# A change to a kernel

A Trainium2 kernel in raw Bass. Each change is traced through the code before it is run; then its result is given, and at the end why.

## The inputs

From the reference program:

~~~python
kernel_name = 'mk_adaln_d1_jaxref_r4_df1b01'
~~~

The reference program's inputs, by name, type and shape:

~~~text
L0_attn_x: float32 [4, 2048, 512]
L0_attn_Wqkv: float32 [1536, 512]
L0_attn_bqkv: float32 [1536]
L0_attn_Wo: float32 [512, 512]
L0_attn_bo: float32 [512]
L0_ffn_gate_weight: float32 [128, 512]
L0_ffn_gate_up_proj: float32 [48, 384, 512]
L0_ffn_down_proj: float32 [48, 512, 192]
L0_ffn_old_to_new: int32 [128]
L0_c: float32 [4, 512]
L0_wmod: float32 [512, 3072]
~~~

## The kernel

This version passes the check below. Parts that the changes do not touch are left out, as marked.

~~~python
from contextlib import ExitStack
import numpy as np
import concourse.bass as bass
from concourse import mybir
F32 = mybir.dt.float32
F32R = mybir.dt.float32r
BF16 = mybir.dt.bfloat16
I32 = mybir.dt.int32
ALU = mybir.AluOpType
ACT = mybir.ActivationFunctionType
AX = mybir.AxisListType
P = 128
NB, T, C, H, HD = 4, 2048, 512, 16, 32
KT = C // P
CH = 512
NCH = T // CH
TPC = CH // P
NT = T // P
GH = P // HD
NG = H // GH
NTOK = NB * T
NOLD, NEW, TOPK = 128, 48, 8
CAP, INTER = 192, 192
HALF = CAP // 2
GATE = C + NEW
ROW = GATE + C
NROW = NTOK + CAP
EPS = 1e-5
SCALE = float(HD) ** -0.5
NEG = -1e30
FLOOR = -104.0
TURN, HELD = 8, 4
# ... lines 33 to 39 left out
ONE = 1
# ... lines 41 to 44 left out
    k[:, K_NEG + 384:K_NEG + 512] = np.where(p[None, :] > p[:, None], NEG, 0.0)
    k[:, K_U:K_U + P] = p[:, None] < p[None, :]
    k[:, K_ONE:K_ONE + P] = 1.0
    k[:, K_I48:K_I48 + NEW] = np.arange(NEW)
    k[:, K_B16:K_B16 + 16] = np.arange(16)
    k[:, K_P1] = p + 1
    k[:, K_BD:K_BD + 8] = p[:, None] % 8 == np.arange(8)[None, :]
    k[:, K_DUM:K_DUM + 16] = NTOK + 1 + (16 * (p[:, None] // 8) + np.arange(16)[None, :]) % CAP
    k[:, K_T4:K_T4 + TPC] = np.arange(TPC)
    k[:, K_MT:K_MT + P] = NEG
    k[:, K_MT + P:K_MT + 2 * P] = np.where(p[:, None] > p[None, :], NEG, 0.0)
    k[:, K_MH:K_MH + TPC] = -0.5
    return k
def rope_tables():
    d = np.arange(HD // 2, dtype=np.float32)
    theta = np.power(np.float32(10000.0), (-np.power(np.float32(2.0), d) / np.float32(HD)).astype(np.float32)).astype(np.float32)
    pos = np.arange(1, T + 1, dtype=np.float32)
    ang = (theta[:, None] * pos[None, :]).astype(np.float32)
    cos = np.cos(ang).astype(np.float32)
    sin = np.sin(ang).astype(np.float32)
    return (np.tile(np.concatenate([cos, cos]), (GH, 1)),
            np.tile(np.concatenate([-sin, sin]), (GH, 1)))
def plan():
    return [(qb, c, min(CH, (qb + 1) * P - c * CH)) for qb in range(NT) for c in range(qb // TPC + 1)]
TILES = plan()
NTILE = len(TILES)
# ... lines 71 to 78 stand in the diff
def stacked(i):
    return len(range(i, H, NBUF))
def extent(j, k):
    r = max(k - TPC * j, 0)
    first = 0 if (j, k) == (0, 1) else r * P
    return first, (r + 1) * P - first if k >= TPC * j else 0
def tile_at(j, k):
    return 2 * j * (j + 1) + k
FIRST_ROUND = [min(r for r in range(NR) if ROUNDS[r][0] == j) for j in range(NCH)]
LAST_ROUND = [max(r for r in range(NR) if ROUNDS[r][0] == j) for j in range(NCH)]
LAST_USE = {(j, i): r for r, (j, ks) in enumerate(ROUNDS) for i in range(len(ks))}
N_SUM = sum(len(ks) - 1 for _, ks in ROUNDS)
SUMS = [sum(len(ks) - 1 for _, ks in ROUNDS[:r + 1]) for r in range(NR)]
ROUND_OF = {tile_at(j, k): r for r, (j, ks) in enumerate(ROUNDS) for k in ks}
def front():
    def tiles(j):
        return [("max", 0, i) for i in range(NTILE) if TILES[i][0] // TPC == j]
    def parts(j, ct):
        return [("turn", j, ct), ("upper", j, ct), ("lower", j, ct)]
    spread = [[] for _ in range(NCK)]
    spread[3] = tiles(0)
    spread[6], spread[7] = tiles(1)[:4], tiles(1)[4:]
    spread[8] = [("most", 0, 0)]
    spread[9] = [("row", 0, 0), ("negated", 0, 0)]
    for i, step in enumerate(tiles(2)):
        spread[10 + i // 3].append(step)
    spread[14], spread[15] = tiles(3)[:4], tiles(3)[4:8]
    for j in range(NCH - 1):
        spread[NG * j].append(("stat", j + 1))
        spread[NG * j + 1].append(("xhat", j + 1))
        for ct in range(KT):
            spread[NG * j + 2] += parts(j + 1, ct)
    out = []
    for n in range(NCK):
        j, g = divmod(n, NG)
        maxima = [step for step in spread[n] if step[0] == "max"]
        out += [("proj", n, 0)] + maxima[0:1]
        if n:
            out += [("sum", n - 1), ("high", n - 1), ("split", n - 1)]
        out += [("proj", n, 1), ("shuffle", n), ("mul", n, 0), ("mul", n, 1)] + maxima[1:2]
        out += [("vproj", j, g)] + maxima[2:] + [step for step in spread[n] if step[0] != "max"]
# ... lines 120 to 132 stand in the diff
    beside[2].append(("most", 0, 1))
    beside[3] += [("row", 0, 1), ("negated", 0, 1)]
    for hh in range(1, H):
        late = 0 if hh > 1 else FIRST_TILES_FROM
        at, span = NR * (hh - 1) + late, NR - late
        for i in range(NTILE):
            beside[at + i * span // NTILE].append(("max", hh, i))
            if i in (FIRST_HALF - 1, NTILE - 1):
                half, n = int(i >= FIRST_HALF), at + i * span // NTILE
                beside[n + 1].append(("most", hh, half))
                beside[n + 2].insert(0, ("row", hh, half))
                negated[n + 2] = ("negated", hh, half)
    for n, step in negated.items():
        beside[n].insert(2, step)
# ... lines 147 to 153 stand in the diff
            elif hh % GH == GH - 1 and hh < H - 1:
                closing[n + 3].append(("join", hh // GH, j))
                for i in range(TPC):
                    closing[n + 3 + i // 2].append(("inverse", hh // GH, j, i))
                closing[n + 5].append(("scale", hh // GH, j))
    last = NR * (H - 1)
    for i, t in enumerate(OUT_AT):
        closing[last + t].append(("out", *divmod(i, TPC)))
        if i == TPC - 1:
            closing[last + t].append(("moments",))
    closing[last + NR].append(("normed",))
    closing[NR * (H - 3)].append(("fold",))
# ... lines 166 to 187 stand in the diff
    return 16 * sum(3 if m % NCH == 0 else 4 for m in range(nn % 2, nn + 1, 2))
STEPS = front() + stream()
USES = [step for step in STEPS if step[0] in ("max", "row")]
EMPTIED = {step: n + 1 for n, step in enumerate(step for step in STEPS if step[0] in ("max", "vproj"))}
FIRST = [step for step in STEPS if step[0] in ("turn", "proj", "vproj")]
N_USE, N_ROW, N_DVE, N_FIRST, N_V = len(USES), 2 * H, len(EMPTIED), len(FIRST), NT
N_QT = N_FIRST - N_V
NFB = 5
def taken_by(step):
    return [use for use in FIRST if use[0] != "vproj"].index(step) + 1
def routing():
    out = [("join", NG - 1, NCH - 1)]
    for j in range(NCH):
        more = j + 1 < NCH
        if j and more:
            out += [("out", j + 1, 0), ("out", j + 1, 1)]
        out += [("turn", j, ct) for ct in range(KT)] + [("logit", j)]
        if j:
            out.append(("slot", j - 1))
        else:
            out += [("inverse", NG - 1, NCH - 1, i) for i in range(TPC)] + [("scale", NG - 1, NCH - 1), ("widen", 2)]
        out.append(("gate", j))
        if j and more:
            out += [("out", j + 1, 2), ("out", j + 1, 3)]
        if more:
            out.append(("stat", j + 1))
        if j == 0:
            out.append(("widen", 3))
        out += [("back", j, t) for t in range(TPC)] + [("old", j, 0), ("old", j, 1)]
        if j == NCH - 1:
            out.append(("lead_stat", j))
        out.append(("new", j))
        if j == NCH - 1:
            out.append(("lead_xhat", j))
        if more:
            out.append(("norm", j + 1))
        out.append(("place", j))
# ... lines 225 to 229 left out
def copied(n):
    return sum(step[0] != "place" for step in TURNED[:n])
class Chain:
# ... lines 233 to 242 left out
    def end(self):
        assert self.k == self.per, self.k
def adaln_block(nc, x, wqkv, bqk, bv, wo, bo, cT, wmod, gwT, o2n_col, o2n_row, wgu, wdn, cos, sin, kst, out):
    with ExitStack() as ctx:
        sems = []
        def sem(name, bumped=True):
            s = ctx.enter_context(nc.semaphore(name))
            if bumped:
                sems.append(s)
# ... lines 252 to 254 left out
        modd = dram("modd", [NB, 6 * C])
# ... lines 256 to 261 left out
        at = [0]
        def place(name, shape, dt):
            size = int(np.prod(shape[1:])) * (2 if dt == BF16 else 4)
            t = nc.alloc_sbuf_tensor_at(name, shape, dt, offset=BASE + at[0])
            at[0] += (size + 63) // 64 * 64
            return t
# ... lines 268 to 274 left out
        onesv = place("onesv", [P, HD], F32)
# ... lines 276 to 289 left out
        mx = place("mx", [P, NT], F32)
        mT = place("mT", [NT // 2, 2, P], F32R)
        OD_AT = at[0]
        od = place("od", [P, 2, CH], F32)
        den = place("den", [P, T], F32)
        OT_AT = at[0]
        ot = place("ot", [P, T], F32)
        FRONT_AT = at[0]
        hTu = place("hTu", [P, 2, KT, CH], F32R)
        st0 = place("st0", [P, 4, CH], F32R)
        vst0 = place("vst0", [P, TPC, NG * P], F32)
        xin1 = place("xin1", [P, TPC, C], F32)
        bvg = place("bvg", [P, NG * P], F32)
        C_END = at[0]
        cs = place("cs", [P, 2, 2, CH], F32)
        W_AT = at[0]
        W = place("W", [P, 2, KT, 3, NG * P], F32R)
        W_END, at[0] = at[0], W_AT + 4 * KT * 3 * NG * P
        Wraw = place("Wraw", [P, KT, 3, NG * P], F32)
        assert at[0] == W_END
        bqg = place("bqg", [P, NG, 2], F32)
        stA = place("stA", [P, TPC, 6], F32)
        mvA = place("mvA", [P, TPC, 2], F32)
        rsA = place("rsA", [P, TPC], F32)
        XIN_AT = at[0]
        xin = [place("xin0", [P, TPC, C], F32), xin1]
# ... lines 316 to 336 stand in the diff
        qs = place("qs", [P, 2, CH], F32)
        t1 = place("t1", [P, 2, 2, CH], F32)
        assert at[0] <= FRONT_AT
        at[0] = QK_END - 8 * T
        hTl = place("hTl", [P, 2, KT, CH], F32R)
        at[0] = QK_END - 8 * T
        hraw = place("hraw", [P, 2, KT, CH], F32)
        assert at[0] <= QK_END
        at[0] = V_END - 4 * NT * P
        st = [st0, place("st1", [P, 4, CH], F32R)]
        assert at[0] <= V_END
        at[0] = PHASE
        csT = place("csT", [P, KT, NB], F32)
        ce = place("ce", [P, KT, NB], F32)
        wm = place("wm", [P, KT, 6 * C], F32)
        mods = place("mods", [NB, 6 * C], F32)
        sgn = place("sgn", [NB, C], F32)
        oc = place("oc", [P, 1], I32)
        ocf = place("ocf", [P, 1], F32)
        orow = place("orow", [P, NOLD], I32)
        kset = place("kset", [P, NK - KEPT], F32)
        zrow = place("zrow", [HALF, ROW], F32)
        assert at[0] <= FRONT_AT
        at[0] = FRONT_AT
        wot = place("wot", [P, KT, C], F32)
        gwt = place("gwt", [P, KT, NOLD], F32)
        rows = place("rows", [P, 2, C], F32)
        otc = place("otc", [P, 2, NG - 1, CH], F32)
# ... lines 365 to 373 stand in the diff
        rep = place("rep", [P, TPC, NOLD], F32)
        msk = place("msk", [P, TPC, NOLD], F32)
        gT = place("gT", [P, TPC, P], F32)
        mTb = place("mTb", [P, TPC, P], BF16)
        Aoh = place("Aoh", [P, TPC, 6, 16, 8], BF16)
        gN = place("gN", [P, TPC, NEW], F32)
        mN = place("mN", [P, TPC, NEW], BF16)
        posi = place("posi", [P, TPC, NEW], I32)
        hi = place("hi", [P, TPC, NEW], I32)
        lo = place("lo", [P, TPC, NEW], I32)
        POS_AT = at[0]
        pos = place("pos", [P, TPC, NEW], F32)
        at[0] = POS_AT
        hib = place("hib", [P, TPC, NEW], BF16)
        lob = place("lob", [P, TPC, NEW], BF16)
        assert at[0] <= OT_AT
# ... lines 390 to 396 stand in the diff
        nmC = place("nmC", [P, TPC], F32)
        lmx = place("lmx", [P, TPC], F32)
        top = place("top", [P, TPC, 8], F32)
        gs = place("gs", [P, TPC], F32)
        at[0] = PHASE
        Rd = place("Rd", [P, 6, 2, 16, 8], F32)
        slot = place("slot", [P, 6, 2, 16], F32)
        tok1 = place("tok1", [P, 6, 16], F32)
        emp = place("emp", [P, 6, 16], F32)
        sidx = place("sidx", [P, 6, 16], I32)
        it = place("it", [HALF, TURN, 2], I32)
        X = place("X", [HALF, HELD, 2, ROW], F32)
        Wg = place("Wg", [P, HELD, KT, 2 * INTER], F32)
        Wd = place("Wd", [HALF, HELD, 2, C], F32)
        XT = place("XT", [P, 2, 2, 2, CAP], F32)
        e1 = place("e1", [HALF, 2, 2, CAP], F32)
        hb = place("hb", [HALF, 2, 2, CAP], F32)
        wv = place("wv", [HALF, 2, 2], F32)
        z = place("z", [HALF, HELD, 2, C], F32)
        PS = ctx.enter_context(nc.psum_tensor("PS", [P, 8, 512], F32))
        S1 = [PS[:, 0], PS[:, 1], PS[:, 2]]
        S2 = [PS[:, 3], PS[:, 4], PS[:, 5]]
        O = [PS[:, 6], PS[:, 7]]
        FB = [PS[:, 3 + i] for i in range(NFB)]
        ident = K[:, K_ID:K_ID + P]
        consts_in = sem("consts_in")
# ... lines 423 to 458 left out
        rope_mul = sem("rope_mul")
# ... lines 460 to 465 left out
        qk_in = [[sem("qk_in%d%d" % (i, j)) for j in range(NCH)] for i in range(NBUF)]
# ... lines 467 to 472 left out
        exp_done = sem("exp_done")
        pv_done = sem("pv_done")
# ... lines 475 to 487 left out
        y_ps = sem("y_ps")
        y_used = sem("y_used")
# ... lines 490 to 547 left out
        def wait_apart(eng, sem, value):
            eng.wait_ge(sem, value if sem in (scat, *xg_in) else ONE + value)
# ... lines 550 to 556 left out
        def _(sp):
# ... lines 558 to 565 left out
            def load_tables(j):
                for i, of in enumerate((cos, sin)):
                    sp.dma_start(cs[:, j % 2, i], of[:, j * CH:(j + 1) * CH]).then_inc(cs_in[j % 2], 16)
# ... lines 569 to 576 left out
            for f in range(2):
                rows_of = slice(NTOK + f * HALF, NTOK + (f + 1) * HALF)
                sp.dma_start(table[rows_of, :], zrow[:, :]).then_inc(mod_out, 16)
                sp.dma_start(out[rows_of, :], zrow[:, 0:C]).then_inc(mod_out, 16)
# ... lines 581 to 583 left out
            for b in batches(sp):
# ... lines 585 to 589 left out
                def stack(hh, j, parts):
                    cols = slice(j * CH, (j + 1) * CH)
                    for blk, pair in enumerate((parts[:, 0::2], parts[:, 1:3], parts[:, 0::3])):
                        sp.dma_start(QKB[hh % NBUF][blk * HD:(blk + 1) * HD, :, cols].bitcast(F32), pair).then_inc(qk_in[hh % NBUF][j], 16)
                def store_parts(n):
                    j, g = divmod(n, NG)
                    wait_apart(sp, q_lo, NCK * b + n + 1)
                    if g == 0:
                        stack(0, j, st[n % 2][0:HD].bitcast(F32))
# ... lines 599 to 604 left out
                def load_values(g):
                    if g >= 2:
                        wait_apart(sp, pv_done, NV * b + NR * GH * (g - 1))
                    sp.dma_start(V[:, g % 2], vd[b, :, :, g * P:(g + 1) * P]).then_inc(v_in[g % 2], 16)
                def move(hh, j):
                    nn = NCH * hh + j
                    own, cols = slice(hh % GH * HD, (hh % GH + 1) * HD), slice(j * CH, (j + 1) * CH)
                    if hh % GH == 0:
                        wait_apart(sp, ot_out[j], 16 * ((NG - 1) * b + hh // GH))
                    wait_apart(sp, o_free, NCH * H * b + nn + 1)
                    for slot_of, whole in enumerate((ot, o1, o2, den)):
                        if j or slot_of != 2:
                            sp.dma_start(whole[own, cols], od[slot_of * HD:(slot_of + 1) * HD, nn % 2]).then_inc(o_moved[nn % 2], 16)
                def max_row(hh, half):
                    wait_apart(sp, mt_ready, 2 * (H * b + hh) + half + 1)
                    sp.dma_start(QKB[hh % NBUF][3 * HD:3 * HD + 1, 0, half * (T // 2):(half + 1) * (T // 2)].bitcast(F32),
                                 mT[:, half].bitcast(F32)).then_inc(mrow_in[half], 16)
                def output_weights():
                    sp.dma_start(wot[:, :, :], wo).then_inc(rows_in, 16)
                    sp.dma_start(gwt[:, :, :], gwT).then_inc(rows_in, 16)
                    sp.dma_start(rows[:, 0], modd[b, GA * C:(GA + 1) * C].partition_broadcast(P)).then_inc(rows_in, 16)
# ... lines 626 to 637 left out
                def store_tokens(j):
                    ci = NCH * b + j
                    wait_apart(sp, y_used, TPC * (ci + 1))
                    sp.dma_start(out[bass.ds(ci * CH, CH), :].rearrange("(t p) c -> p t c", p=P), x1[:, j % 2]).then_inc(x1_out[j % 2], 16)
                for n in range(NCK):
                    j, g = divmod(n, NG)
                    if g == 1 and j + 2 < NCH:
                        load_input(j + 2)
                    if g == 1 and 0 < j < NCH - 1:
                        wait_apart(sp, rope_mul, 2 * (NCK * b + NG * j))
# ... lines 648 to 654 left out
                for i in range(2):
                    wait_apart(sp, st_out[i], 16 * (NCK // 2) * (b + 1))
                    wait_apart(sp, v_out[i], 32 * (NCH // 2) * (b + 1))
                def load_stack(hh):
                    g, h = divmod(hh, GH)
                    for j in range(NCH):
                        stack(hh, j, qkd[b, g, h * HD:(h + 1) * HD, :, j * CH:(j + 1) * CH])
                for hh in range(1, H + 1):
                    g, h = divmod(hh, GH)
                    if hh >= 2:
                        wait_apart(sp, s2_ready, NPT_B * b + NTILE * (hh - 1))
                    if hh == 1:
                        load_stack(1)
                    if hh + 1 < H:
# ... lines 669 to 673 left out
                    if hh == H - 1:
# ... lines 675 to 680 left out
                    sp.dma_start(table[bass.ds(at, P), GATE:ROW], modd[b, GB * C:(GB + 1) * C].partition_broadcast(P)).then_inc(gb_out, 16)
# ... lines 682 to 684 left out
                    if hh < H:
# ... lines 686 to 696 left out
                move(H - 1, NCH - 1)
                meet(sp, 2 * b + 2)
                def store_rows(j):
                    ci = NCH * b + j
                    wait_apart(sp, u_act, copied(N_TURNED) * b + copied(TURNED.index(("back", j, TPC - 1)) + 1))
                    sp.dma_start(table[bass.ds(ci * CH, CH), 0:C].rearrange("(t p) c -> p t c", p=P), h2[:, :, :]).then_inc(h2_out, 16)
                    wait_apart(sp, n_sb, ci + 1)
                    sp.dma_start(table[bass.ds(ci * CH, CH), C:GATE].rearrange("(t p) c -> p t c", p=P), gN[:, :, :]).then_inc(g_out, 16)
# ... lines 705 to 726 left out
            def list_of(ee, u):
                here = idxd[bass.ds(ee * (256 * TURN), 256 * TURN)].rearrange("(a e b) -> e a b", e=8, b=16)[u, 0:CAP // 16]
                for f in range(2):
                    own = slice(f * HALF // 16, (f + 1) * HALF // 16)
                    sp.dma_start(it[:, u, f:f + 1], here[own].rearrange("a (b o) -> a b o", o=1),
# ... lines 732 to 737 left out
            wait_apart(sp, gb_out, 16 * NB * H)
# ... lines 739 to 750 left out
        def _(pool):
# ... lines 752 to 767 left out
            for b in batches(pool):
                meet(pool, 2 * b + 1)
                nc.gpsimd.memset(QKB[0][3 * HD:3 * HD + 1, 1, :].bitcast(F32), 1.0).then_inc(ones_set, 1)
                wait_apart(pool, ones_set, 4 * b + 1)
                nc.gpsimd.memset(part[:, :, :], -3e38).then_inc(ones_set, 1)
                def widen(j):
# ... lines 774 to 778 left out
                    nc.gpsimd.tensor_tensor(xc[:, j % 2], xc[:, j % 2], rows[:, 1:2].broadcast_to([P, TPC, C]), ALU.add).then_inc(xg_ready, 1)
                def join(g, j):
                    nn = NCH * (GH * g + GH - 1) + j
                    cols = slice(j * CH, (j + 1) * CH)
                    pool.wait_ge(o_moved[nn % 2], ONE + moved(NCH * H - 2 + nn % 2) * b + moved(nn))
# ... lines 784 to 787 left out
                def scale(g, j):
                    cols = slice(j * CH, (j + 1) * CH)
                    pool.wait_ge(joined, ONE + N_JOIN * (NG * b + g) + 2 * j + 1)
                    pool.wait_ge(den_inv, ONE + TPC * (NCK * b + NCH * g + j + 1))
# ... lines 792 to 795 left out
                for step in STEPS:
# ... lines 797 to 801 left out
                    elif kind == "second":
                        for i in range(2):
                            wait_apart(pool, st_out[i], 16 * (NCK // 2) * (b + 1))
                        wait_apart(pool, valued, N_V * (b + 1))
                        wait_apart(pool, rope_mul, 2 * NCK * (b + 1))
                        wait_apart(pool, v_out[1], 32 * (NCH // 2) * (b + 1))
                        for i in range(1, NBUF):
                            nc.gpsimd.memset(QKB[i][3 * HD:3 * HD + 1, 1, :].bitcast(F32), 1.0).then_inc(ones_set, 1)
                        wait_apart(pool, ones_set, 4 * b + 4)
                    elif kind == "mul":
                        _, n, i = step
                        j = n // NG
                        chunk = NCK * b + n
                        table_of = cs[:, j % 2, i:i + 1].broadcast_to([P, 2, CH])
                        if n % NG == 0 and i == 0:
                            pool.wait_ge(cs_in[j % 2], ONE + 32 * (NCH // 2 * b + j // 2 + 1))
                        if i == 0:
                            pool.wait_ge(f_act, ONE + N_QT * b + taken_by(("proj", n, 1)))
                            if n >= 2:
                                pool.wait_ge(q_lo, ONE + chunk - 1)
                            nc.gpsimd.tensor_tensor(t1[:, n % 2], qraw[:, n % 2], table_of, ALU.mult).then_inc(rope_mul, 1)
                        else:
                            pool.wait_ge(q_shuf, ONE + chunk + 1)
                            nc.gpsimd.tensor_tensor(qs[:, :, :], qs[:, :, :], table_of, ALU.mult).then_inc(rope_mul, 1)
                    elif kind == "fold":
                        pool.wait_ge(rows_in, ONE + 64 * (b + 1))
                        nc.gpsimd.tensor_tensor(rows[:, 1], rows[:, 0], rows[:, 1], ALU.mult).then_inc(gabo, 1)
                        for k in range(KT):
                            nc.gpsimd.tensor_tensor(wot[:, k], wot[:, k], rows[:, 0], ALU.mult).then_inc(wo_gated, 1)
                    elif kind == "widen":
                        widen(step[1])
                    elif kind == "plus":
                        _, hh, r = step
                        j, ks = ROUNDS[r]
                        at = NR * hh + r
# ... lines 837 to 846 stand in the diff
                    elif kind == "join":
                        join(*step[1:])
                    elif kind == "scale":
                        scale(*step[1:])
                    elif kind == "moments":
                        spread_of(0)
                meet(pool, 2 * b + 2)
                for step in ROUTING:
                    if step[0] == "stat":
                        spread_of(step[1])
                    elif step[0] == "widen":
                        widen(step[1])
                    elif step[0] == "lead_stat" and not last_batch(b):
                        power(b + 1, 0)
                    elif step[0] == "lead" and not last_batch(b):
                        for ct in range(KT):
                            lower(b + 1, 0, ct)
                    elif step[0] == "join":
                        join(*step[1:])
                    elif step[0] == "scale":
                        scale(*step[1:])
            meet(pool, 2 * NB + 1)
            def gather(ee, u):
                wait_apart(pool, it_in[u], 32 * (ee + 1))
                k = u % HELD
                for f in range(2):
# ... lines 873 to 889 left out
        def _(act):
            act.wait_ge(consts_in, ONE + 96)
            nc.scalar.activation(ce[:, :, :], csT[:, :, :], ACT.Exp, scale=-1.0).then_inc(silu_e, 1)
# ... lines 893 to 896 left out
            def lead_parts(b):
                act.wait_ge(modb_set, ONE + b + 1)
                for ct in range(KT):
                    act.wait_ge(turned, ONE + KT * NCH * b + ct + 1)
                    nc.scalar.activation(hraw[:, 0, ct], PS[:, ct % 2], ACT.Identity,
                                         bias=modb[:, ct:ct + 1], scale=modb[:, KT + ct:KT + ct + 1]).then_inc(led, 1)
# ... lines 903 to 905 left out
            for b in batches(act):
                meet(act, 2 * b + 1)
                def norm(j):
# ... lines 909 to 911 left out
                    for t in range(TPC):
                        nc.scalar.activation(xn[:, t, :], x1[:, j % 2, t, :], ACT.Identity, bias=nmC[:, t:t + 1], scale=rsC[:, t:t + 1]).then_inc(xn_ready, 1)
                n0 = 0
                for step in STEPS:
                    kind = step[0]
                    if kind == "turn":
                        _, j, ct = step
                        act.wait_ge(turned, ONE + KT * NCH * b + KT * j + ct + 1)
                        nc.scalar.activation(hraw[:, j % 2, ct], FB[n0 % NFB], ACT.Identity,
                                             bias=modb[:, ct:ct + 1], scale=modb[:, KT + ct:KT + ct + 1]).then_inc(f_act, 1)
                        n0 += 1
                    elif kind == "upper":
                        _, j, ct = step
                        act.wait_ge(f_act, ONE + N_QT * b + taken_by(("turn", j, ct)))
                        nc.scalar.activation(hTu[:, j % 2, ct], hraw[:, j % 2, ct], ACT.Copy).then_inc(h_upper, 1)
                    elif kind == "proj":
                        _, n, i = step
                        act.wait_ge(projected, ONE + 2 * NCK * b + 2 * n + i + 1)
                        if n:
                            act.wait_ge(rope_mul, ONE + 2 * (NCK * b + n - 1))
                        nc.scalar.activation(qraw[:, n % 2, i], FB[n0 % NFB], ACT.Identity, bias=bqg[:, n % NG, i:i + 1]).then_inc(f_act, 1)
                        n0 += 1
                    elif kind == "vproj":
                        n0 += 1
                    elif kind == "high":
                        n = step[1]
                        j, g = divmod(n, NG)
                        act.wait_ge(rope_add, ONE + NCK * b + n + 1)
                        act.wait_ge(st_out[n % 2], ONE + 16 * (NCK // 2 * b + n // 2))
                        if g == 2:
                            act.wait_ge(qk_in[0][j], ONE + 48 * (stacked(0) * b + 1))
                        nc.scalar.activation(st[n % 2][:, 0::2], t1[:, n % 2], ACT.Copy).then_inc(q_hi, 1)
                    elif kind == "copy":
                        _, hh, j = step
                        nn = NCH * hh + j
                        act.wait_ge(pv_done, ONE + NV * b + NR * hh + LAST_ROUND[j] + 1)
                        if nn >= 2:
                            act.wait_ge(o_moved[nn % 2], ONE + moved(NCH * H - 2 + nn % 2) * b + moved(nn - 2))
                        if nn == 0:
                            act.wait_ge(q_lo, ONE + NCK * (b + 1))
                        nc.scalar.activation(od[:, nn % 2], O[j % 2], ACT.Copy).then_inc(o_free, 1)
                    elif kind == "score":
                        _, hh, r, k = step
                        j = ROUNDS[r][0]
                        t = NTILE * hh + tile_at(j, k)
# ... lines 957 to 968 stand in the diff
                n = 0
                for step in ROUTING:
                    kind, j = step[:2]
                    ci = NCH * b + j
                    if kind == "norm":
                        norm(j)
                    elif kind == "turn":
                        ct = step[2]
                        if ct == 0:
                            act.wait_ge(l_ps, ONE + ci)
                        wait_apart(act, u_ready, N_TURNED * b + n + 1)
                        nc.scalar.activation(h2T[:, ct, :], PS[:, 2 + n % 2], ACT.Identity, bias=modb[:, 2 * KT + ct:2 * KT + ct + 1],
                                             scale=modb[:, 3 * KT + ct:3 * KT + ct + 1]).then_inc(u_act, 1)
                        n += 1
                    elif kind == "back":
                        t = step[2]
                        act.wait_ge(u_ready, ONE + N_TURNED * b + n + 1)
                        if t == 0:
                            act.wait_ge(h2_out, ONE + 16 * ci)
                        nc.scalar.activation(h2[:, t, :], PS[:, 2 + n % 2], ACT.Copy).then_inc(u_act, 1)
                        n += 1
                    elif kind == "old":
                        act.wait_ge(u_ready, ONE + N_TURNED * b + n + 1)
                        if j == 0:
                            act.wait_ge(ot_ready[NCH - 1], ONE + NG * (b + 1))
# ... lines 994 to 1000 left out
                    elif kind == "gate":
                        act.wait_ge(key_ready, ONE + ci + 1)
                        nc.scalar.activation(ex[:, :, :], key[:, :, :], ACT.Exp).then_inc(ex_ready, 1)
# ... lines 1004 to 1009 left out
            def exp_gate(ee, u):
# ... lines 1011 to 1013 left out
                nc.scalar.activation(e1[:, u % 2], gate_up_banks(u)[0], ACT.Exp, scale=-1.0).then_inc(e_ready, 1)
# ... lines 1015 to 1024 left out
        def _(pe):
            mm = nc.tensor.matmul
            pe.wait_ge(cs_ready, ONE + 1)
            for m in range(6):
                for k in range(KT):
                    last = mm(PS[0:NB, m], csT[:, k, :], wm[:, k, m * C:(m + 1) * C], start=k == 0, stop=k == KT - 1)
                last.then_inc(mod_ps, 1)
            pe.wait_ge(mod_done, ONE + 1)
            for i in range(4 * KT):
                m, ct = (SA, CA1, SB, CB1)[i // KT], i % KT
                last = nc.tensor.transpose(PS[:, 6, i * NB:(i + 1) * NB], mods[:, m * C + ct * P:m * C + (ct + 1) * P], K[0:NB, K_ID:K_ID + NB])
# ... lines 1036 to 1045 left out
            for b in batches(pe):
                meet(pe, 2 * b + 1)
                def rows_out(j, t):
# ... lines 1049 to 1055 left out
                    for k in range(KT):
                        rows_of = otc[:, j % 2, k, t * P:(t + 1) * P] if k < NG - 1 else ot[:, j * CH + t * P:j * CH + (t + 1) * P]
                        last = mm(PS[:, t % 2], rows_of, wot[:, k, :], start=k == 0, stop=k == KT - 1)
                    last.then_inc(y_ps, 1)
                n0, n1 = 0, 0
                for step in STEPS:
# ... lines 1062 to 1080 left out
                    if kind == "turn":
                        _, j, ct = step
# ... lines 1083 to 1086 left out
                    elif kind == "proj":
                        _, n, i = step
                        j, g = divmod(n, NG)
# ... lines 1090 to 1094 left out
                        for k in range(KT):
                            for w, h in TERMS:
                                last = mm(bank, W[:, w, k, i, g * P:(g + 1) * P], (hTu, hTl)[h][:, j % 2, k],
                                          start=(k, w, h) == (0, *TERMS[0]), stop=(k, w, h) == (KT - 1, *TERMS[-1]))
                        last.then_inc(projected, 1)
                    elif kind == "vproj":
                        _, j, t = step
                        for k in range(KT):
                            for w, h in TERMS:
                                last = mm(bank, (hTu, hTl)[h][:, j % 2, k, t * P:(t + 1) * P], W[:, w, k, 2],
                                          start=(k, w, h) == (0, *TERMS[0]), stop=(k, w, h) == (KT - 1, *TERMS[-1]))
                        last.then_inc(valued, 1)
                    elif kind == "max":
                        _, hh, i = step
                        qb, c, w = TILES[i]
                        if qb % TPC == 0 and c == 0:
                            pe.wait_ge(qk_in[hh % NBUF][qb // TPC], ONE + 48 * (stacked(hh % NBUF) * b + hh // NBUF + 1))
                        mm(s1[:, 0:w], QKB[hh % NBUF][0:3 * HD, 0, qb * P:(qb + 1) * P], QKB[hh % NBUF][0:3 * HD, 1, c * CH:c * CH + w],
                           start=True, stop=True).then_inc(s1_ready, 1)
                    elif kind == "row":
                        _, hh, half = step
                        pe.wait_ge(max_all, ONE + 2 * (H * b + hh) + half + 1)
                        nc.tensor.transpose(s1[0:NT // 2, 0:P], mx[:, half * (NT // 2):(half + 1) * (NT // 2)], ident).then_inc(s1_ready, 1)
                    elif kind == "score":
                        _, hh, r, k = step
                        j = ROUNDS[r][0]
                        if k == 0 and j % 2 == 0:
                            pe.wait_ge(mrow_in[j // 2], ONE + 16 * (H * b + hh + 1))
                            if hh == 1:
                                wait_apart(pe, ones_set, 4 * b + 4)
                            if hh == 0:
                                wait_apart(pe, ones_set, 4 * b + 2)
                                pe.wait_ge(f_act, ONE + N_QT * (b + 1))
                                pe.wait_ge(s1_dve, ONE + N_DVE * b + EMPTIED["vproj", NCH - 1, TPC - 1])
                        t = NTILE * hh + tile_at(j, k)
                        first, masked = extent(j, k)
                        if t >= NS2:
                            pe.wait_ge(exp_done, ONE + NPT_B * b + t - NS2 + 1)
                        last = mm(S2[t % NS2][:, first:CH], QKB[hh % NBUF][0:3 * HD + 1, 1, k * P:(k + 1) * P],
                                  QKB[hh % NBUF][0:3 * HD + 1, 0, j * CH + first:(j + 1) * CH], start=True, stop=masked == 0)
                        if masked:
                            last = mm(S2[t % NS2][:, first:first + masked], idbf[:, :], mtbf[:, 2 * P - masked:2 * P], start=False, stop=True)
                        last.then_inc(s2_ready, 1)
                    elif kind == "value":
                        _, hh, r = step
                        j, ks = ROUNDS[r]
                        g, h, at, nn = hh // GH, hh % GH, NR * hh + r, NCH * hh + j
                        pe.wait_ge(sum_done, ONE + N_SUM * H * b + N_SUM * hh + SUMS[r])
                        if hh == 0:
                            c = ks[-1] // TPC
                            pe.wait_ge(v_out[c % 2], ONE + 32 * (NCH // 2 * b + c // 2 + 1))
                        if h == 0 and g > 0 and r == 0:
                            pe.wait_ge(v_in[g % 2], ONE + 16 * ((2 * b + g // 2 + 1) if g % 2 else b + 1))
# ... lines 1148 to 1161 stand in the diff
                n = 0
                for step in ROUTING:
                    kind, j = step[:2]
                    ci = NCH * b + j
                    if kind in ("turn", "back", "old", "place"):
                        if n >= 2:
                            if TURNED[n - 2][0] == "place":
                                pe.wait_ge(u_dve, ONE + NCH * b + n - 1 - copied(n - 1))
                            else:
                                pe.wait_ge(u_act, ONE + copied(N_TURNED) * b + copied(n - 1))
                        bank = PS[:, 2 + n % 2]
                        n += 1
                    if kind == "out":
                        rows_out(j, step[2])
                    elif kind == "turn":
                        ct = step[2]
                        pe.wait_ge(xn_ready, ONE + TPC * (ci + 1))
                        for t in range(TPC):
                            last = nc.tensor.transpose(bank[:, t * P:(t + 1) * P], xn[:, t, ct * P:(ct + 1) * P], ident)
                        last.then_inc(u_ready, 1)
                    elif kind == "lead":
                        if not last_batch(b):
                            pe.wait_ge(y_used, ONE + TPC * NCH * (b + 1))
                            lead_turns(b + 1)
                    elif kind == "logit":
                        pe.wait_ge(u_act, ONE + copied(N_TURNED) * b + copied(TURNED.index(("turn", j, KT - 1)) + 1))
                        pe.wait_ge(n_sb, ONE + ci)
                        for t in range(TPC):
                            for ct in range(KT):
                                last = mm(PS[:, 4, t * NOLD:(t + 1) * NOLD], h2T[:, ct, t * P:(t + 1) * P], gwt[:, ct, :], start=ct == 0, stop=ct == KT - 1)
# ... lines 1192 to 1202 left out
                    elif kind == "new":
                        pe.wait_ge(u_act, ONE + copied(N_TURNED) * b + copied(TURNED.index(("old", j, 1)) + 1))
                        for t in range(TPC):
                            mm(PS[:, 4, t * 96:t * 96 + NEW], gT[:, t, :], Mold[:, :], start=True, stop=True)
                            last = mm(PS[:, 4, t * 96 + NEW:t * 96 + 96], mTb[:, t, :], Mbf[:, :], start=True, stop=True)
                        last.then_inc(n_ps, 1)
                    elif kind == "place":
                        pe.wait_ge(n_sb, ONE + ci + 1)
                        for t in range(TPC + 1):
                            o = bank[:, t * NEW:(t + 1) * NEW]
                            for i in range(t):
                                last = mm(o, onesbf[:, :], mN[:, i, :], start=i == 0, stop=t == TPC and i == t - 1)
                            if t < TPC:
                                last = mm(o, Ubf[:, :], mN[:, t, :], start=t == 0, stop=True)
                        last.then_inc(u_ready, 1)
                    elif kind == "slot":
                        if j == 0:
                            pe.wait_ge(r_sb, ONE + b)
                        for half in range(2):
                            pe.wait_ge(ab_ready, ONE + 2 * ci + half + 1)
                            for g in range(6):
                                for t in range(half * TPC // 2, (half + 1) * TPC // 2):
                                    last = mm(PS[:, 5 + g // 2, (g % 2) * 256:(g % 2 + 1) * 256],
# ... lines 1226 to 1241 left out
            def gate_up(ee, u):
# ... lines 1243 to 1246 left out
                for i in range(2):
                    for q in range(2):
                        for k in range(KT):
                            o = (2 * i + q) * HALF
                            last = mm(banks[i][:, q, :], Wg[:, u % HELD, k, o:o + HALF], XT[:, u % 2, k // 2, k % 2, :],
                                      start=k == 0, stop=k == KT - 1)
                    last.then_inc(gu_ps, 1)
            def down(ee, u):
# ... lines 1255 to 1257 left out
                for f in range(2):
                    for q in range(2):
                        last = mm(PS[0:HALF, 6 + f, :], hb[:, u % 2, q, f * HALF:(f + 1) * HALF], Wd[:, u % HELD, q, :], start=q == 0, stop=q == 1)
# ... lines 1261 to 1272 left out
        def _(dve):
# ... lines 1274 to 1284 left out
            v.tensor_copy(onesv[:, :], kset[:, K_ONE - KEPT:K_ONE - KEPT + HD])
# ... lines 1286 to 1293 left out
            for m in range(6):
                dve.wait_ge(mod_ps, ONE + m + 1)
                dst = mods[:, m * C:(m + 1) * C]
# ... lines 1297 to 1336 left out
            for b in batches(dve):
                meet(dve, 2 * b + 1)
                v.tensor_copy(modb[:, 2 * KT:4 * KT], modc[:, b, 2 * KT:4 * KT])
                def residual(j, t):
                    ci = NCH * b + j
                    if j == 0 and t == 0:
                        dve.wait_ge(s2_ready, ONE + NPT_B * b + NTILE * (H - 1))
# ... lines 1344 to 1347 left out
                    v.tensor_tensor(x1[:, j % 2, t, :], PS[:, t % 2], xc[:, j % 2, t, :], ALU.add).then_inc(y_used, 1)
                    wait_apart(dve, y_used, TPC * ci + t + 1)
                    v.bn_stats(stC[:, t, :], x1[:, j % 2, t, :]).then_inc(st_done, 1)
# ... lines 1351 to 1363 left out
                def inverse(g, j, i):
                    cols = slice(j * CH + i * P, j * CH + (i + 1) * P)
                    nn = NCH * (GH * g + GH - 1) + j
                    dve.wait_ge(o_moved[nn % 2], ONE + moved(NCH * H - 2 + nn % 2) * b + moved(nn))
                    v.reciprocal(den[:, cols], den[:, cols]).then_inc(den_inv, 1)
                swap = list(range(HD // 2, HD)) + list(range(HD // 2))
                n0, n1 = 0, 0
                for step in STEPS:
# ... lines 1372 to 1378 left out
                    elif kind == "vproj":
                        _, j, t = step
# ... lines 1381 to 1387 left out
                    elif kind == "shuffle":
                        n = step[1]
                        dve.wait_ge(rope_add, ONE + NCK * b + n)
                        wait_apart(dve, f_act, N_QT * b + taken_by(("proj", n, 1)))
                        v.stream_shuffle(qs[:, :, :], qraw[:, n % 2], swap).then_inc(q_shuf, 1)
                    elif kind == "sum":
                        n = step[1]
                        dve.wait_ge(rope_mul, ONE + 2 * (NCK * b + n + 1))
                        v.tensor_tensor(t1[:, n % 2], t1[:, n % 2], qs[:, :, :], ALU.add).then_inc(rope_add, 1)
                    elif kind == "split":
                        n = step[1]
                        dve.wait_ge(q_hi, ONE + NCK * b + n + 1)
                        dve.wait_ge(rope_add, ONE + NCK * b + n + 1)
                        v.tensor_tensor(st[n % 2][:, 1::2], t1[:, n % 2], st[n % 2][:, 0::2], ALU.subtract).then_inc(q_lo, 1)
                    elif kind == "max":
                        _, hh, i = step
# ... lines 1404 to 1408 left out
                        if cc == qb // TPC:
                            v.tensor_tensor_reduce(out=s1[:, 0:w], in0=s1[:, 0:w], in1=K[:, K_NEG + CH - w:K_NEG + CH],
                                                   scale=1.0, scalar=-3e38, op0=ALU.add, op1=ALU.max,
# ... lines 1412 to 1422 left out
                    elif kind == "negated":
                        _, hh, half = step
                        dve.wait_ge(mrow_in[half], ONE + 16 * (H * b + hh))
# ... lines 1426 to 1563 left out
            def scaled(ee, u):
# ... lines 1565 to 1567 left out
                v.tensor_copy(wv[:, u % 2, :], X[:, k, :, bass.ds(C + TURN * ee + u, 1)].rearrange("p f o -> p (f o)")).then_inc(wv_ready, 1)
# ... lines 1569 to 1580 left out
def laid_out(L0_attn_x, L0_attn_Wqkv, L0_attn_bqkv, L0_attn_Wo, L0_attn_bo, L0_ffn_gate_weight, L0_ffn_gate_up_proj,
# ... lines 1582 to 1588 left out
    dn = np.asarray(L0_ffn_down_proj).transpose(0, 2, 1).reshape(NEW, 2, HALF, C)
    a = {
        "x": np.asarray(L0_attn_x).reshape(NB, NCH, CH, C),
# ... lines 1592 to 1594 left out
        "wo": rows_first(np.asarray(L0_attn_Wo).T, C),
        "bo": np.asarray(L0_attn_bo),
        "cT": rows_first(np.asarray(L0_c).T, NB),
        "wmod": rows_first(np.asarray(L0_wmod), 6 * C),
# ... lines 1599 to 1606 left out
def kernel(**inputs):
# ... lines 1608 to 1612 left out
    out = nc.dram_tensor("out", (NROW, C), F32, kind="ExternalOutput").ap()
    adaln_block(nc, *args, out)
    r = run_bass_kernel_spmd(nc, [arrays], core_ids=[0])
    return r.results[0]["out"][:NTOK].reshape(NB, T, C)
~~~

## The check

Each version is built for the chip and then run in the instruction-level simulator with its race detector on. The run must end, and the outputs must be finite and agree with the reference within bounds. A version can fail by a data race, a semaphore race, a deadlock, NaN or inf, wrong values, a read of memory that it has not written, or a refusal by the build. The simulator fills memory that was never written with NaN and refuses most reads of bytes that still belong to an earlier tile.

## Change 1, to the kernel above

~~~diff
--- before.py
+++ after.py
@@ -71,8 +71,8 @@
 SHAPES = ((2, 2), (3, 2, 3), (3, 3, 3, 3), (3, 3, 3, 3, 2, 2))
 ROUNDS = [(j, tuple(range(sum(shape[:r]), sum(shape[:r + 1])))) for j, shape in enumerate(SHAPES) for r in range(len(shape))]
 NR = len(ROUNDS)
-BURST, NBUF = 3, 3
-NPT, NSM, LAG = 18, 6, 5
+NBUF = 3
+NPT, NSM, LAG = 12, 4, 3
 N_JOIN = 2 * NCH - 1
 NS1 = NS2 = 3
 NCK = NCH * NG
@@ -120,13 +120,11 @@
     return out + [("sum", NCK - 1), ("high", NCK - 1), ("split", NCK - 1), ("second",)]
 FIRST_HALF = sum(qb < NT // 2 for qb, _, _ in TILES)
 LAST_CHUNK = sum(qb < NT - TPC for qb, _, _ in TILES) + 8
-FIRST_TILES_FROM = 6
-COPY_BEHIND = 3
-OUT_AT = (10, 10, 11, 12, 14, 15, 15, 16)
+FIRST_TILES_FROM = 4
+OUT_AT = (10, 10, 11, 12, 13, 14, 15, 16)
 def stream():
     closing = [[] for _ in range(NR * H + 12)]
     beside = [[] for _ in range(NR * H)]
-    copies = [[] for _ in range(NR * H // BURST + 4)]
     negated = {}
     for i in range(LAST_CHUNK, NTILE):
         beside[(i - LAST_CHUNK) // 4].append(("max", 0, i))
@@ -147,7 +145,7 @@
     for hh in range(H):
         for j in range(NCH):
             n = NR * hh + LAST_ROUND[j] + LAG
-            copies[(NR * hh + LAST_ROUND[j]) // BURST + 2].append(("copy", hh, j))
+            closing[n].append(("copy", hh, j))
             if hh == H - 1 and j < NCH - 1:
                 closing[n + 2] += [("join", NG - 1, j), *(("inverse", NG - 1, j, i) for i in range(TPC))]
                 closing[n + 3].append(("scale", NG - 1, j))
@@ -166,22 +164,17 @@
     closing[last - 1].append(("widen", 0))
     closing[last + 5].append(("widen", 1))
     out = []
-    for n in range(0, NR * H + 12, BURST):
-        late = copies[n // BURST]
+    for n in range(0, NR * H + 12, 2):
         if n < NR * H:
-            here = [divmod(n + i, NR) for i in range(BURST)]
+            here = [divmod(n, NR), divmod(n + 1, NR)]
             tiles = [("score", hh, r, k) for hh, r in here for k in ROUNDS[r][1]]
-            aside = sum(beside[n:n + BURST], [])
+            aside = beside[n] + beside[n + 1]
             for i in range(max(len(tiles), len(aside))):
                 out += tiles[i:i + 1] + aside[i:i + 1]
-                if i == COPY_BEHIND:
-                    out += late
             out += [("plus", *of) for of in here]
-        if BURST <= n < NR * H + BURST:
-            out += [("value", *divmod(n - BURST + i, NR)) for i in range(BURST)]
-        if n >= NR * H:
-            out += late
-        out += sum(closing[n:n + BURST], [])
+        if 2 <= n < NR * H + 2:
+            out += [("value", *divmod(n - 2, NR)), ("value", *divmod(n - 1, NR))]
+        out += closing[n] + closing[n + 1]
     return out
 NV, NPT_B = NR * H, NTILE * H
 def moved(nn):
@@ -316,21 +309,13 @@
         SPARE_AT = at[0]
         vst = [vst0, place("vst1", [P, TPC, NG * P], F32)]
         at[0] = W_AT
-        Pt0 = place("Pt0", [P, 12, CH], F32)
-        Sm0 = place("Sm0", [P, 4, CH], F32)
+        Pt = place("Pt", [P, NPT, CH], F32)
+        Sm = place("Sm", [P, NSM, CH], F32)
         o1 = place("o1", [P, T], F32)
         o2 = place("o2", [P, T], F32)
         assert at[0] <= W_END
-        at[0] = C_END
-        Sm1 = place("Sm1", [P, 2, CH], F32)
-        Pt1 = place("Pt1", [P, 1, CH], F32)
-        assert at[0] <= W_AT
         at[0] = XIN_AT
         QK2 = place("QK2", [P, 2, T], F32R)
-        Pt2 = place("Pt2", [P, 5, CH], F32)
-        PT_END = at[0]
-        Pt = [of[:, i] for of, n in ((Pt0, 12), (Pt1, 1), (Pt2, 5)) for i in range(n)]
-        Sm = [of[:, i] for of, n in ((Sm0, 4), (Sm1, 2)) for i in range(n)]
         QKB = [QK[:, 0], QK[:, 1], QK2]
         at[0] = OD_AT
         qraw = place("qraw", [P, 2, 2, CH], F32)
@@ -365,9 +350,9 @@
         xc = place("xc", [P, 2, TPC, C], F32)
         assert at[0] <= C_END
         at[0] = PHASE
-        x1 = place("x1", [P, 2, TPC, C], F32)
         xn = place("xn", [P, TPC, C], F32)
         h2 = place("h2", [P, TPC, C], F32)
+        x1 = place("x1", [P, 2, TPC, C], F32)
         h2T = place("h2T", [P, KT, CH], F32)
         key = place("key", [P, TPC, NOLD], F32)
         ex = place("ex", [P, TPC, NOLD], F32)
@@ -390,7 +375,6 @@
         at[0] = SPARE_AT
         B1 = place("B1", [P, TPC, 6, P], BF16)
         B2 = place("B2", [P, TPC, 6, 2, P], BF16)
-        assert at[0] >= PT_END
         stC = place("stC", [P, TPC, 6], F32)
         mvC = place("mvC", [P, TPC, 2], F32)
         rsC = place("rsC", [P, TPC], F32)
@@ -837,10 +821,10 @@
                         pool.wait_ge(exp_done, ONE + NPT_B * b + NTILE * hh + tile_at(j, ks[-1]) + 1)
                         if at >= NSM:
                             pool.wait_ge(pv_done, ONE + NV * b + at - NSM + 1)
-                        of = [Pt[(NTILE * hh + tile_at(j, k)) % NPT] for k in ks]
+                        of = [Pt[:, (NTILE * hh + tile_at(j, k)) % NPT] for k in ks]
                         for i in range(1, len(ks)):
                             first, _ = extent(j, ks[i])
-                            total = Sm[at % NSM][:, first:CH]
+                            total = Sm[:, at % NSM, first:CH]
                             if i == 2:
                                 pool.wait_ge(sum_done, ONE + N_SUM * H * b + N_SUM * hh + SUMS[r] - 1)
                             nc.gpsimd.tensor_tensor(total, of[0][:, first:CH] if i == 1 else total, of[i][:, first:CH], ALU.add).then_inc(sum_done, 1)
@@ -957,12 +941,10 @@
                         first, _ = extent(j, k)
                         if t == 0:
                             act.wait_ge(w_out, ONE + 16)
-                        if t == 12:
-                            act.wait_ge(rope_mul, ONE + 2 * NCK * (b + 1))
                         act.wait_ge(s2_ready, ONE + NPT_B * b + t + 1)
                         if t >= NPT:
                             act.wait_ge(pv_done, ONE + NV * b + NR * ((t - NPT) // NTILE) + ROUND_OF[(t - NPT) % NTILE] + 1)
-                        nc.scalar.activation(Pt[t % NPT][:, first:CH], S2[t % NS2][:, first:CH], ACT.Exp, scale=SCALE).then_inc(exp_done, 1)
+                        nc.scalar.activation(Pt[:, t % NPT, first:CH], S2[t % NS2][:, first:CH], ACT.Exp, scale=SCALE).then_inc(exp_done, 1)
                     elif kind == "normed":
                         norm(0)
                 meet(act, 2 * b + 2)
@@ -1148,14 +1130,14 @@
                         if r == FIRST_ROUND[j] and nn >= 2:
                             pe.wait_ge(o_free, ONE + NCH * H * b + nn - 1)
                         begins = r == FIRST_ROUND[j]
-                        of = [Pt[(NTILE * hh + tile_at(j, k)) % NPT] for k in ks]
+                        of = [Pt[:, (NTILE * hh + tile_at(j, k)) % NPT] for k in ks]
                         firsts = [extent(j, k)[0] for k in ks]
                         for i, k in enumerate(ks):
                             mm(O[j % 2][i * HD:(i + 1) * HD, firsts[i]:CH], V[:, g % 2, k, h * HD:(h + 1) * HD], of[i][:, firsts[i]:CH],
                                start=begins, stop=r == LAST_USE[j, i])
                         if firsts[1] > firsts[0]:
                             mm(O[j % 2][3 * HD:P, firsts[0]:firsts[1]], onesv[:, :], of[0][:, firsts[0]:firsts[1]], start=begins, stop=False)
-                        mm(O[j % 2][3 * HD:P, firsts[1]:CH], onesv[:, :], Sm[at % NSM][:, firsts[1]:CH], start=begins, stop=r == LAST_ROUND[j]).then_inc(pv_done, 1)
+                        mm(O[j % 2][3 * HD:P, firsts[1]:CH], onesv[:, :], Sm[:, at % NSM, firsts[1]:CH], start=begins, stop=r == LAST_ROUND[j]).then_inc(pv_done, 1)
                     elif kind == "out":
                         rows_out(*step[1:])
                 meet(pe, 2 * b + 2)
~~~

### Trace

1. Hunks in order.
- Constants: `BURST` goes; `NPT, NSM, LAG` go from 18, 6, 5 to 12, 4, 3.
- `FIRST_TILES_FROM` 6 to 4; `COPY_BEHIND` and `copies` go; `OUT_AT` changes two entries.
- `("copy", hh, j)` moves to `closing[NR*hh + LAST_ROUND[j] + LAG]`; touches `O`, `od`, `o_free`, `pv_done`.
- The stream loop steps by 2 rounds; values trail by 2.
- `Pt`, `Sm` become single tensors at `W_AT`.
- `x1` moves from first to third at `PHASE`.
- `assert at[0] >= PT_END` goes.
- Pool `plus`, ACT `score`, PE `value`: indexing; ACT loses the `t == 12` wait on `rope_mul`.

2. Numbers. NR = 2+3+4+6 = 15, NTILE = 40, FIRST_ROUND = 0, 2, 5, 9, LAST_ROUND = 1, 4, 8, 14. NR*H = 240; `closing` has 252 entries; the last trip reads 250, 251.

3. Space. `Pt` 12×2 KiB and `Sm` 4×2 KiB equal the old `Pt0`, `Sm0`; `o1`, `o2` keep their addresses; 48 KiB equals `W`. The removed `rope_mul` wait guarded `Pt1` (slot 12) over `cs`. Nothing lies over `cs` now, so it leaves safely.

4. `Pt` ring: can a score's exp wait on a value that PE issues after a dependent score? A group has at most 6 tiles. Exp of t waits on `pv_done` for tile t−12, at least two groups back; its values stand at the end of the previous group in PE order. Head 0: group 0 tiles 0–3, group 2 tiles 4–8, group 4 tiles 9–14. Tile 12 needs round 0, issued in group 2; tile 14 needs round 1, same group. No cycle.

5. `Sm` ring: `plus` at `at` waits `pv_done >= at-3`, the value of round at−4, issued in the previous group; value at−2 waits on `sum_done` of the previous group. The rings of 4 and 12 fit two pairs.

6. Copy against `o_free`. Copy of chunk j sits at LAST+3, output at the end of the group containing that index; the value of LAST is in the group containing LAST+2, which is the same or the earlier group, so the copy follows. PE waits `o_free >= nn-1` at FIRST_ROUND[j] for chunk nn−2. j=2: value of round 5 is at index 7; copy of j=0 at index 4. j=3: value index 11, copy j=1 at 7. Next head j=0: value index 17, copy j=2 at 11. Next head j=1: value index 19, copy j=3 at 17. Even heads: 17 lies in group 16, 19 in group 18. Odd heads (offset 15): copy at 32, value at 34, groups 32 and 34. The copy always comes a group earlier on ACT, and copies stay in order of nn.

7. Maxima. Head 1: at = 4, span = 11; FIRST_HALF = 12; i=11 gives n = 4+3 = 7, i=39 gives n = 4+10 = 14; `most` at 15, `row` at 16, `negated` at 16. The score needing `mrow_in[1]` is j=2, round 5 of head 1, index 20. Half 0: row at 9, needed at 15. Heads above 1: i=39 gives at+14, row at at+16; for head 15, 210+16 = 226 < 240; needed at 230. Head 0's half 1 row is at index 3 and head 1's tiles start at 4; `mx` order: `row` (0,1) in `beside[3]` precedes `max` (1,0) in `beside[4]`. The row of (hh,1) at at+16 versus the next head's max tiles from at+15: those write half 0 columns first. The DVE waits are left out; the step order is consistent.

8. `OUT_AT`, last = 225. Joins for head 15: j=0 at n+2 = 225+1+3+2 = last+6, scale last+7; j=1 join last+9, scale last+10. Outs for j=0 at last+10..12, after scale last+7; outs for j=1 at last+13..16, after scale last+10. `widen` 0 at last−1, `widen` 1 at last+5. `moments` at last+12, `normed` at last+15. `rows_out` uses `PS[:, t % 2]`, banks 0 and 1 of `S1`; the last S1 uses are head 15's row at index 226 = last+1, before last+10. No cycle appears.

9. The `x1` move. `residual` writes `x1[:, j % 2, t]` during the attention of head 15, guarded by `dve.wait_ge(s2_ready, ... NTILE * (H - 1))`: all scores through head 14 are done. `norm(0)` writes `xn` at last+15. The question is what lies at `PHASE` during attention. The placements of `QK` and `V` are left out (lines 276 to 289). From the printed lines: `QKB = [QK[:, 0], QK[:, 1], QK2]`, each 2×T×4 = 16 KiB, so `QK` is 32 KiB; `hTl` fills `QK_END - 8*T`, the second half. Head 15 uses `QKB[15 % 3] = QK[:, 0]`; head 13 uses `QK[:, 1]`; head 14 uses `QK2`.

10. If `QK` starts at `PHASE`, the old `x1` (16 KiB at `PHASE`) would lie over `QK[:, 0]`, which head 15 reads while outs begin at last+10; the passing version would race. So `QK[:, 0]` is not in the first 16 KiB. If `V` (NT×2×128×4 = 16 KiB) came first, `V[:, 1]` is live in head 15 and old `x1` would cover it as well. So this reading is incomplete: the offsets of `QK[:, i]` and what stands at `PHASE` are unprinted. What follows from the passing code: bytes PHASE..+16 KiB are free once head 14's scores end, and PHASE+16..24 KiB (old `xn`) are writable at `norm(0)`, whose waits are left out.

11. One layout fits the wait: the wait on head 14's scores frees a QK buffer. With NBUF = 3 the buffer of head 13 is `QK[:, 1]`. If `PHASE` were the start of `QK`, the new order puts `x1` at PHASE+16..32 KiB, exactly `QK[:, 1]`, free after head 13, and `xn` at PHASE..+8 KiB over `QK[:, 0]`, plane 0, written at `normed` = last+15 = 240, after all ACT exps of head 15 in program order. That fits the new order well. But the old order passes, and under this layout old `x1` slot 0 would overwrite plane 0 (queries) of head 15 at last+10 while rounds up to 14 read query columns of chunk 3. `x1[:, 0, 3]` covers bytes 6..8 KiB, chunk 3's queries, written at `OUT_AT` 12. In the old burst order, closing 237 (last+12) is in group 237, after that group's scores, but only unprinted waits could order it. So this layout conflicts with the passing version unless lines 1344–1347 order it.

12. The opposite layout fits the passing version: `PHASE` holds a buffer free by head 14, and the following 16 KiB is either live in head 15 or not. Old `xn` sits there and is written only at index 240, after every head-15 score; that late timing agrees with those bytes being live until head 15's scores end. The new `x1` covers PHASE+16..32 KiB and is written from last+10, with only the head-14 wait printed. PE reads of `QKB[0]` in rounds 11–14 are then not ordered against the DVE write: `residual` waits on `y_ps`, which follows PE scores only up to its own group.

13. Weighing. The schedule changes close on printed lines (steps 3–8). The open access is the DVE write to moved `x1` during head 15. The passing layout proves only the first 16 KiB free at that point; step 11's layout, under which the move is safe, disagrees with the passing code; step 12's layout gives a write over bytes PE still reads. The addresses are unprinted, so the finding is probable, not certain. Forecast: a data race on `x1` against head 15's operands.

Verdict before the run: it fails with a data race (chance of passing: 42 in 100).

### Result

The version passed the check. It also gave the right result on a Trainium2 chip.

## Why change 1 passed

A near version failed with a data race:

~~~text
RaceCondition: Single-core race (core 0)
WRITE(x1_112) without proper synchronization with prior op READ(QK_64) which is PE instruction #3201, but this WRITE is only synchronized with PE instructions through #3200.
Prior Instruction I-24554 :  PE Matmult wait:S[exp_done]>=R[PE_tmp_24551] out=[dt.float32@PS_set+1536:[[4096, 128], [1, 512]]] in=[dt.float32r@QK_64_set+1536:[[8192, 97], [1, 512]], dt.float32r@QK_64_set+3584:[[8192, 97], [1, 128]]] start_tensor_calc=True stop_tensor_calc=False tile_size=(128, 128) tile_position=(0, 0) 
[cut]
~~~

From that version to this one:

~~~diff
--- before.py
+++ after.py
@@ -351,7 +351,7 @@
         assert at[0] <= C_END
         at[0] = PHASE
-        x1 = place("x1", [P, 2, TPC, C], F32)
         xn = place("xn", [P, TPC, C], F32)
         h2 = place("h2", [P, TPC, C], F32)
+        x1 = place("x1", [P, 2, TPC, C], F32)
         h2T = place("h2T", [P, KT, CH], F32)
         key = place("key", [P, TPC, NOLD], F32)
~~~

The risk is the DVE write to `x1` in `residual` during head 15. The message shows that the old `x1` lies over `QK`, whose row is 8192 elements. Offsets 1536 and 3584 are the chunk-3 queries and key tile k = 12 of `QK[:, 0]`, likely head 15, round 13, stream index 238. `x1[:, 0, 3]` covers elements 1536–2047 if `QK` starts at `PHASE` (likely; not printed).

The rule comes from the message and the Trainium skill's PSUM page: matmuls complete in program order, so the write is ordered only after PE work up to its `rows_out` matmul, likely #3200.

The original kernel has the same placement, and `BURST` = 3 protected it. Group 237 issues the scores of rounds 12–14 before `closing[237]`, which holds `("out", 0, 3)`. With a step of 2, index 237 closes group 236, so the score of round 13 (#3201) follows unordered.

The move puts `xn` and `h2` (8 KiB each) first, so `x1` lands on `QK[:, 1]`, last used by head 13. `dve.wait_ge(s2_ready, ONE + NPT_B * b + NTILE * (H - 1))` covers every score through head 14. `xn` now overlays head 15's queries, but `norm(0)` runs at index 240, after ACT has waited on `s2_ready` for the last tile.

The trace in hindsight. Step 11 found the right layout, then dropped it: "only unprinted waits could order it". It noted that closing 237 follows its group's scores, but did not count them: rounds 12, 13 and 14, the last of head 15. `last.then_inc(y_ps, 1)` comes after them, and step 12 itself relies on that wait.

Step 10 is false: "the passing version would race". The old outs at 235, 235 and 236 cover query chunks 0–2, finished by round 8. The j = 1 outs start at 239, after all scores. The layout therefore fits both versions. What step 10 drew from it is unsupported too: that `QK[:, 0]` is not in the first 16 KiB, and that those bytes are free once head 14's scores end, which step 13 repeats as proved.

Step 12's layout rested on the late write of `xn`, which step 11's layout allows as well, and on what step 10 drew, and its race exists in neither passing version.

Step 9 placed `hTl` at `QK_END - 8 * T`, but no step set the accesses of `hTl` and `hraw`, which likely share bytes with the moved `x1`, against those of `x1`. Their waits are partly left out. The counts in steps 2–8 hold.

To carry over. When a change regroups the step stream of a kernel with overlaid SBUF tensors, place each overlay write among the PE steps in both the old and the new grouping, slice by slice. Reject an inferred layout only after checking whether in-order matmul completion already covered the last reads in the passing version.
